# Graph attention layers, causal attention and routed top-2 experts in float32

A Trainium2 kernel in Tile, and a series of changes to it. Each change is traced through the code, then its result is given.

The kernel runs two graph-attention layers over 2708 nodes, a causal attention block after the first, and a top-2 mixture of eight experts after each. In `experts`, `gates` and `places` give every chosen (token, expert) pair a row in the DRAM tile `xs`, and GpSimd indirect DMAs copy token rows there; `fill` writes 128 padding rows behind each expert's last token. `slots` builds a table of 50 blocks, holding an expert and a first row each, and a software-pipelined loop fetches a block of 128 rows, runs that expert's three matrices on TensorE and accumulates the result into `acc` by indirect DMA. Engine order comes from dependency tracking on the tiles, with rotating buffers such as the four of tag `xt`.

## The inputs

The reference program's inputs, by name, type and shape:

~~~text
x: float32 [2708, 256]
adj: float32 [2708, 2708]
L0_gnn_weight: float32 [256, 256]
L0_gnn_conv_weight1: float32 [256, 1]
L0_gnn_conv_weight2: float32 [256, 1]
L0_gnn_bias: float32 [256]
L0_ffn_ln1_w: float32 [256]
L0_ffn_ln2_w: float32 [256]
L0_ffn_wq: float32 [256, 256]
L0_ffn_wk: float32 [128, 256]
L0_ffn_wv: float32 [128, 256]
L0_ffn_wo: float32 [256, 256]
L0_ffn_router_w: float32 [8, 256]
L0_ffn_w1: float32 [8, 682, 256]
L0_ffn_w2: float32 [8, 256, 682]
L0_ffn_w3: float32 [8, 682, 256]
L1_gnn_W: float32 [256, 256]
L1_gnn_b: float32 [256]
L1_gnn_S: float32 [512]
L1_ffn_router_w: float32 [8, 256]
L1_ffn_w1: float32 [8, 682, 256]
L1_ffn_w2: float32 [8, 256, 682]
L1_ffn_w3: float32 [8, 682, 256]
~~~

## The kernel

This version passes the check below.

~~~python
from contextlib import ExitStack
import numpy as np
import concourse.bass as bass
import concourse.tile as tile
from concourse import mybir
from concourse._compat import with_exitstack
from concourse.masks import make_causal_mask, make_identity
F32 = mybir.dt.float32
AF = mybir.ActivationFunctionType
ALU = mybir.AluOpType
AX = mybir.AxisListType
I32 = mybir.dt.int32
PE, SP = mybir.EngineType.PE, mybir.EngineType.SP
PSUM = bass.MemoryType.PSUM
P = 128
N = 2708
C = 256
KC = C // P
NT = (N + P - 1) // P
GW = 512
GROUPS = [(c, min(GW, N - c)) for c in range(0, N, GW)]
NH, NKV, HD = 4, 2, 64
NREP = NH // NKV
HA = HD + 1
NE = 8
HID = 682
NHC = (HID + P - 1) // P
HH = HID // 2
CAP = (NT + 1) * P
ROW = 268
NS = (2 * N + NE * (P - 1)) // P
NEG = -1e30
V_C1, V_C2, V_SS, V_SD, V_B1, V_LN1, V_LN2 = range(0, 14, 2)
def rows(t):
    return min(P, N - t * P)
def hid_rows(k):
    return min(P, HID - k * P)
@with_exitstack
def adj_ffn_kernel(ctx, tc, x, adj, vecs, bias_rows, tab, w_gnn0, w_gnn1, wqkv, wo,
                   r0, r1, w1_0, w3_0, w2_0, w1_1, w3_1, w2_1, out):
    nc = tc.nc
    const = ctx.enter_context(tc.tile_pool(name="const", bufs=1))
    resid = ctx.enter_context(tc.tile_pool(name="resid", bufs=1))
    small = ctx.enter_context(tc.tile_pool(name="small", bufs=4))
    rowp = ctx.enter_context(tc.tile_pool(name="rowp", bufs=3))
    XR = resid.tile([P, NT, ROW], F32, name="XR")
    nc.gpsimd.memset(XR[:, :, C + 1 + NE:], 0.0)
    vec = const.tile([P, 14], F32, name="vec")
    nc.scalar.dma_start(out=vec, in_=vecs)
    wg = []
    for i, w in enumerate((w_gnn0, w_gnn1)):
        wt = const.tile([P, KC, C], F32, name=f"wg{i}")
        nc.scalar.dma_start(out=wt, in_=w.rearrange("(k p) c -> p k c", p=P))
        wg.append(wt)
    brow = const.tile([P, 2, C], F32, name="brow")
    nc.scalar.dma_start(out=brow.rearrange("p a c -> p (a c)"), in_=bias_rows.to_broadcast([P, 2 * C]))
    rw = []
    for i, w in enumerate((r0, r1)):
        wt = const.tile([P, KC, NE], F32, name=f"rw{i}")
        nc.scalar.dma_start(out=wt, in_=w.rearrange("(k p) e -> p k e", p=P))
        rw.append(wt)
    ident = const.tile([P, P], F32, name="ident")
    make_identity(nc, ident)
    offdiag = const.tile([P, P], F32, name="offdiag")
    nc.vector.tensor_scalar(offdiag, ident, -1.0, 1.0, ALU.mult, ALU.add)
    mhalf = const.tile([P, 1], F32, name="mhalf")
    nc.gpsimd.memset(mhalf, -0.5)
    rev = const.tile([P, NE], F32, name="rev")
    nc.gpsimd.iota(rev, pattern=[[-1, NE]], base=NE, channel_multiplier=0,
                   allow_small_or_imprecise_dtypes=True)
    def ramp(name, shape, pattern, base=0, mult=0):
        t = const.tile(shape, F32, name=name)
        nc.gpsimd.iota(t, pattern=pattern, base=base, channel_multiplier=mult,
                       allow_small_or_imprecise_dtypes=True)
        return t
    pidx = ramp("pidx", [P, 1], [[0, 1]], 0, 1)
    part = ramp("part", [P, NE], [[CAP, NE]])
    eidx = ramp("eidx", [P, NE], [[1, NE]])
    steps = ramp("steps", [P, NT], [[P, NT]])
    sidx = ramp("sidx", [P, NS], [[1, NS]])
    upto = ramp("upto", [P, NE, NE], [[1, NE], [-1, NE]])
    nc.vector.tensor_scalar(upto, upto, 0.0, None, ALU.is_ge)
    tail = const.tile([P, 1], F32, name="tail")
    nc.vector.tensor_scalar(tail, pidx, float(rows(NT - 1)), None, ALU.is_lt)
    allones = const.tile([P, P], F32, name="allones")
    nc.gpsimd.memset(allones, 1.0)
    before = ramp("before", [P, P], [[1, P]], 0, -1)
    nc.vector.tensor_scalar(before, before, 0.0, None, ALU.is_gt)
    none = const.tile([P, ROW], F32, name="none")
    nc.gpsimd.memset(none, 0.0)
    nc.gpsimd.iota(none[:, C:C + 1].bitcast(I32), pattern=[[0, 1]], base=N, channel_multiplier=1)
    def power_mhalf(src, r, mul, eps):
        v = small.tile([P, 1], F32, tag="pv", name="pv")
        nc.vector.tensor_scalar(v[:r], src, mul, eps, ALU.mult, ALU.add)
        rs = small.tile([P, 1], F32, tag="prs", name="prs")
        nc.gpsimd.tensor_tensor(out=rs[:r], in0=v[:r], in1=mhalf[:r], op=ALU.pow)
        return rs
    def layernorm(dst, src, r):
        st = small.tile([P, nc.vector.BN_STATS_DIM], F32, tag="st", name="st")
        nc.vector.bn_stats(out=st[:r], in_=src)
        mv = small.tile([P, nc.vector.BN_AGGR_DIM], F32, tag="mv", name="mv")
        nc.vector.bn_aggr(out=mv[:r], in_=st[:r])
        rs = power_mhalf(mv[:r, 1:2], r, 1.0, 1e-5)
        nc.vector.tensor_scalar(dst, src, mv[:r, 0:1], rs[:r], ALU.subtract, ALU.mult)
    def rmsnorm(dst, src, r):
        sq = rowp.tile([P, C], F32, tag="sq", name="sq")
        ss = small.tile([P, 1], F32, tag="ss", name="ss")
        nc.vector.scalar_tensor_tensor(sq[:r], src, 1.0, src, ALU.mult, ALU.mult, accum_out=ss[:r])
        rs = power_mhalf(ss[:r], r, 1.0 / C, 1e-6)
        nc.vector.tensor_scalar(dst, src, rs[:r], None, ALU.mult)
    def transpose_row(dst, src, r, psum, weight=None):
        pt = psum.tile([P, KC, P], F32, tag="tr", name="pt")
        for k in range(KC):
            nc.tensor.transpose(pt[:, k, :r], src[:r, k * P:(k + 1) * P], ident[:r, :r])
        if weight is None:
            nc.scalar.copy(dst, pt[:, :, :r])
        else:
            for k in range(KC):
                nc.scalar.activation(dst[:, k, :], pt[:, k, :r], AF.Copy,
                                     scale=vec[:, weight + k:weight + k + 1])
    def whole(a, b):
        for t in range(0, NT - 1, 7):
            yield a[:, t:t + 7, :], b[t * P:(t + 7) * P, :].rearrange("(t p) c -> p t c", p=P)
        yield a[:rows(NT - 1), NT - 1, :], b[(NT - 1) * P:N, :]
    def load_x(pool, src, layer):
        X = pool.tile([P, NT, C], F32, name=f"X{layer}")
        nc.gpsimd.memset(X[:, NT - 1, :], 0.0)
        for a, b in whole(X, src):
            nc.sync.dma_start(out=a, in_=b)
        return X
    def gnn(X, layer):
        v_src, v_dst = ((V_C1, V_C2), (V_SS, V_SD))[layer]
        w = wg[layer]
        with ExitStack() as s:
            keep = s.enter_context(tc.tile_pool(name=f"gkeep{layer}", bufs=1))
            adjp = s.enter_context(tc.tile_pool(name=f"adjp{layer}", bufs=3))
            h = keep.tile([P, NT, C], F32, name=f"h{layer}")
            dst_row = keep.tile([P, N], F32, name=f"dst_row{layer}")
            src_col = keep.tile([P, NT], F32, name=f"src_col{layer}")
            def load_adj(t):
                a = adjp.tile([P, N], F32, tag="adj", name=f"adj{layer}_{t}")
                nc.sync.dma_start(out=a[:rows(t)], in_=adj[t * P:t * P + rows(t), :])
                return a
            ahead = [load_adj(t) for t in range(2)]
            with tc.tile_pool(name=f"gprep{layer}", bufs=1) as prep, \
                    tc.tile_pool(name=f"gps{layer}", bufs=2, space=PSUM) as ps:
                xnT = prep.tile([P, KC, N], F32, name="xnT")
                hT = prep.tile([P, KC, N], F32, name="hT")
                vb = prep.tile([P, KC, P], F32, name="vb")
                for k in range(KC):
                    nc.vector.tensor_copy(vb[:, k, :], vec[:, v_dst + k:v_dst + k + 1].to_broadcast([P, P]))
                for t in range(NT):
                    r = rows(t)
                    xn = rowp.tile([P, C], F32, tag="xn", name="xn")
                    layernorm(xn[:r], X[:r, t, :], r)
                    transpose_row(xnT[:, :, t * P:t * P + r], xn, r, ps)
                psc = ps.tile([P, NT], F32, tag="psc", name="psc", bufs=1)
                for c0, wd in GROUPS:
                    for co in range(KC):
                        ph = ps.tile([P, GW], F32, tag="ph", name="ph")
                        for k in range(KC):
                            nc.tensor.matmul(ph[:, :wd], w[:, k, co * P:(co + 1) * P], xnT[:, k, c0:c0 + wd],
                                             start=(k == 0), stop=(k == KC - 1))
                        if layer == 0:
                            nc.scalar.copy(hT[:, co, c0:c0 + wd], ph[:, :wd])
                        else:
                            nc.scalar.activation(hT[:, co, c0:c0 + wd], ph[:, :wd], AF.Identity,
                                                 bias=vec[:, V_B1 + co:V_B1 + co + 1])
                    for t in range(c0 // P, (c0 + wd + P - 1) // P):
                        r = rows(t)
                        pn = ps.tile([P, C], F32, tag="pn", name="pn", bufs=1)
                        for k in range(KC):
                            nc.tensor.matmul(pn[:r], xnT[:, k, t * P:t * P + r], w[:, k, :],
                                             start=(k == 0), stop=(k == KC - 1))
                        if layer == 0:
                            nc.vector.tensor_copy(h[:r, t, :], pn[:r])
                        else:
                            nc.vector.tensor_tensor(h[:r, t, :], pn[:r], brow[:r, 1, :], ALU.add)
                        for k in range(KC):
                            nc.tensor.matmul(psc[:r, t:t + 1], hT[:, k, t * P:t * P + r],
                                             vec[:, v_src + k:v_src + k + 1],
                                             start=(k == 0), stop=(k == KC - 1))
                    pb = ps.tile([P, GW], F32, tag="pb", name="pb", bufs=1)
                    for k in range(KC):
                        nc.tensor.matmul(pb[:, :wd], vb[:, k, :], hT[:, k, c0:c0 + wd],
                                         start=(k == 0), stop=(k == KC - 1))
                    nc.vector.tensor_copy(dst_row[:, c0:c0 + wd], pb[:, :wd])
                nc.vector.tensor_copy(src_col[:, :NT - 1], psc[:, :NT - 1])
                r = rows(NT - 1)
                nc.vector.tensor_copy(src_col[:r, NT - 1:], psc[:r, NT - 1:])
            with tc.tile_pool(name=f"gwork{layer}", bufs=3) as work, \
                    tc.tile_pool(name=f"gpt{layer}", bufs=4) as ptp, \
                    tc.tile_pool(name=f"gps2{layer}", bufs=3, space=PSUM) as ps, \
                    tc.tile_pool(name=f"gpo{layer}", bufs=2, space=PSUM) as pso:
                def softmax_row(t, a):
                    r = rows(t)
                    u = work.tile([P, N], F32, tag="u", name=f"u{layer}_{t}")
                    nc.scalar.activation(u[:r], dst_row[:r], AF.Identity, bias=src_col[:r, t:t + 1])
                    slope = 0.2 if layer == 0 else 0.01
                    nc.vector.scalar_tensor_tensor(u[:r], u[:r], slope, u[:r], ALU.mult, ALU.max)
                    if layer == 1:
                        nc.vector.tensor_scalar(a[:r], a[:r], 0.0, NEG, ALU.is_equal, ALU.mult)
                        nc.vector.tensor_tensor(a[:r, t * P:t * P + r], a[:r, t * P:t * P + r],
                                                offdiag[:r, :r], ALU.mult)
                    nc.vector.tensor_tensor(u[:r], u[:r], a[:r], ALU.add)
                    nm = small.tile([P, 1], F32, tag="nm", name="nm")
                    nc.vector.tensor_reduce(nm[:r], u[:r], AX.X, ALU.max, negate=True)
                    sm = small.tile([P, 1], F32, tag="sm", name="sm")
                    nc.scalar.activation(u[:r], u[:r], AF.Exp, bias=nm[:r], accum_out=sm[:r])
                    ri = small.tile([P, 1], F32, tag="ri", name="ri")
                    nc.vector.reciprocal(ri[:r], sm[:r])
                    if layer == 1:
                        nc.vector.tensor_scalar(ri[:r], ri[:r], -1.0, None, ALU.mult)
                    return u, ri
                def aggregate(t, u):
                    r = rows(t)
                    po = pso.tile([P, C], F32, tag="po", name="po")
                    def product(j0, pT):
                        for j in range(j0, min(j0 + 4, NT)):
                            nc.tensor.matmul(po[:r], pT[:rows(j), j - j0, :r], h[:rows(j), j, :],
                                             start=(j == 0), stop=(j == NT - 1))
                    last = None
                    for b, j0 in enumerate(range(0, NT, 4)):
                        js = range(j0, min(j0 + 4, NT))
                        pt = ps.tile([P, 4, P], F32, tag="pt", name="pt")
                        pT = ptp.tile([P, 4, P], F32, tag="pT", name="pT")
                        for j in js:
                            nc.tensor.transpose(pt[:rows(j), j - j0, :r], u[:r, j * P:j * P + rows(j)],
                                                ident[:r, :r])
                        full = sum(rows(j) == P for j in js)
                        if b % 2:
                            nc.vector.tensor_copy(pT[:, :full, :r], pt[:, :full, :r])
                        else:
                            nc.scalar.copy(pT[:, :full, :r], pt[:, :full, :r])
                        if full < len(js):
                            q = rows(NT - 1)
                            nc.vector.tensor_copy(pT[:q, full, :r], pt[:q, full, :r])
                        if last is not None:
                            product(*last)
                        last = (j0, pT)
                    product(*last)
                    return po
                def finish(t, po, ri):
                    r = rows(t)
                    xt = X[:r, t, :]
                    if layer == 0:
                        nc.vector.scalar_tensor_tensor(xt, po[:r], ri[:r], xt, ALU.mult, ALU.add)
                        nc.gpsimd.tensor_tensor(out=xt, in0=xt, in1=brow[:r, 0, :], op=ALU.add)
                    else:
                        z = rowp.tile([P, C], F32, tag="z", name="z")
                        nc.vector.tensor_scalar(z[:r], po[:r], ri[:r], 88.0, ALU.mult, ALU.min)
                        nc.scalar.activation(z[:r], z[:r], AF.Exp)
                        nc.vector.tensor_scalar(z[:r], z[:r], 1.0, None, ALU.add)
                        nc.vector.reciprocal(z[:r], z[:r])
                        nc.gpsimd.tensor_tensor(out=xt, in0=xt, in1=z[:r], op=ALU.add)
                nxt = softmax_row(0, ahead[0])
                for t in range(NT):
                    cur = nxt
                    if t + 2 < NT:
                        ahead.append(load_adj(t + 2))
                    if t + 1 < NT:
                        nxt = softmax_row(t + 1, ahead[t + 1])
                    po = aggregate(t, cur[0])
                    finish(t, po, cur[1])
    def attention(X, XB):
        with ExitStack() as s:
            ap = s.enter_context(tc.tile_pool(name="attn", bufs=1))
            qT = ap.tile([HA, NT, NH, P], F32, name="qT")
            kT = ap.tile([HA, NKV, N], F32, name="kT")
            V = ap.tile([P, NT, NKV, HA], F32, name="V")
            wo_sb = ap.tile([HA, NH, C], F32, name="wo_sb")
            nc.vector.memset(wo_sb[0:1], 0.0)
            nc.scalar.dma_start(out=wo_sb[1:HA], in_=wo.rearrange("(h d) c -> d h c", d=HD))
            ones = ap.tile([1, HA], F32, name="ones")
            nc.vector.memset(ones, 1.0)
            cmask = ap.tile([P, P], F32, name="cmask")
            make_causal_mask(nc, cmask, mask_val=NEG)
            cmaskT = ap.tile([P, P], F32, name="cmaskT")
            nc.gpsimd.memset(cmaskT, 0.0)
            nc.gpsimd.affine_select(out=cmaskT, in_=cmaskT, compare_op=ALU.is_ge, fill=NEG, base=0,
                                    pattern=[[1, P]], channel_multiplier=-1)
            nc.vector.memset(qT[:, NT - 1, :, :], 0.0)
            nc.vector.memset(V[:, :, :, 0:1], 1.0)
            with tc.tile_pool(name="af", bufs=2) as af, \
                    tc.tile_pool(name="afp", bufs=1, space=PSUM) as afp, \
                    tc.tile_pool(name="afs", bufs=3, space=PSUM) as afs:
                tb = af.tile([P, NT, 2 * HD], F32, name="tb", bufs=1)
                nc.scalar.dma_start(out=tb, in_=tab.rearrange("p (t d) -> p t d", t=NT))
                wq_sb = af.tile([P, KC, 2 * C], F32, name="wq_sb", bufs=1)
                nc.scalar.dma_start(out=wq_sb, in_=wqkv.rearrange("(k p) d -> p k d", p=P))
                def front(t):
                    r = rows(t)
                    layernorm(XB[:r, t, :], X[:r, t, :], r)
                    hn = rowp.tile([P, C], F32, tag="xn", name="hn")
                    rmsnorm(hn[:r], XB[:r, t, :], r)
                    hT = af.tile([P, KC, P], F32, tag="hT", name="hTt")
                    transpose_row(hT[:, :, :r], hn, r, afp, V_LN1)
                    pq = afp.tile([P, 2 * C], F32, tag="qkv", name="pq")
                    for k in range(KC):
                        nc.tensor.matmul(pq[:r], hT[:, k, :r], wq_sb[:, k, :],
                                         start=(k == 0), stop=(k == KC - 1))
                    nqk = NH + NKV
                    z = pq[:r, :nqk * HD].rearrange("p (h d) -> p h d", d=HD)
                    half = HD // 2
                    def over(a, b):
                        return tb[:r, t, a:b].unsqueeze(1).to_broadcast([r, nqk, b - a])
                    ra = af.tile([P, nqk, HD], F32, tag="ra", name="ra")
                    rb = af.tile([P, nqk, HD], F32, tag="rb", name="rb")
                    nc.vector.tensor_tensor(ra[:r], z, over(0, HD), ALU.mult)
                    nc.vector.tensor_tensor(rb[:r, :, :half], z[:, :, half:], over(HD, HD + half), ALU.mult)
                    nc.vector.tensor_tensor(rb[:r, :, half:], z[:, :, :half], over(HD + half, 2 * HD), ALU.mult)
                    nc.scalar.copy(V[:r, t, :, 1:], pq[:r, nqk * HD:].rearrange("p (h d) -> p h d", d=HD))
                    qk = af.tile([P, nqk, HA], F32, tag="qk", name="qk")
                    nc.gpsimd.memset(qk[:, :NH, 0:1], 0.0)
                    nc.gpsimd.memset(qk[:, NH:, 0:1], 1.0)
                    nc.gpsimd.tensor_tensor(out=qk[:r, :, 1:], in0=ra[:r], in1=rb[:r], op=ALU.add)
                    pqT = afp.tile([HA, NH, P], F32, tag="pqT", name="pqT")
                    for i in range(NH):
                        nc.tensor.transpose(pqT[:, i, :r], qk[:r, i, :], ident[:r, :r])
                    nc.scalar.copy(qT[:, t, :, :r], pqT[:, :, :r])
                    pkT = afp.tile([HA, NKV, P], F32, tag="pkT", name="pkT")
                    for i in range(NKV):
                        nc.tensor.transpose(pkT[:, i, :r], qk[:r, NH + i, :], ident[:r, :r])
                    nc.scalar.copy(kT[:, :, t * P:t * P + r], pkT[:, :, :r])
                def row_max(t):
                    r = rows(t)
                    end = t * P + r
                    chunks = [(c, min(GW, end - c)) for c in range(0, end, GW)]
                    mx = small.tile([P, NH, len(GROUPS)], F32, tag="mx", name="mx")
                    for i in range(NH):
                        for n, (c0, wd) in enumerate(chunks):
                            sc = afs.tile([P, GW], F32, tag="sc", name="sc")
                            nc.tensor.matmul(sc[:r, :wd], qT[:, t, i, :r], kT[:, i // NREP, c0:c0 + wd],
                                             start=True, stop=True)
                            if c0 + wd == end:
                                d = sc[:r, wd - r:wd]
                                nc.vector.tensor_tensor(d, d, cmask[:r, :r], ALU.add)
                            nc.vector.tensor_reduce(mx[:r, i, n:n + 1], sc[:r, :wd], AX.X, ALU.max)
                    nm = small.tile([P, NH], F32, tag="nmh", name="nmh")
                    nc.vector.tensor_reduce(nm[:r], mx[:r, :, :len(chunks)], AX.X, ALU.max, negate=True)
                    pm = afp.tile([1, NH, P], F32, tag="pm", name="pm")
                    for i in range(NH):
                        nc.tensor.transpose(pm[:, i, :r], nm[:r, i:i + 1], ident[:r, :r])
                    nc.vector.tensor_copy(qT[0:1, t, :, :r], pm[:, :, :r])
                for t in range(NT):
                    front(t)
                    if t:
                        row_max(t - 1)
                row_max(NT - 1)
            with tc.tile_pool(name="ab", bufs=2) as ab, \
                    tc.tile_pool(name="abe", bufs=4) as abe, \
                    tc.tile_pool(name="abs", bufs=3, space=PSUM) as abs_, \
                    tc.tile_pool(name="abo", bufs=2, space=PSUM) as abo, \
                    tc.tile_pool(name="abm", bufs=1, space=PSUM) as abm:
                W2 = NREP * P
                for t0 in range(0, NT, 2):
                    yT = ab.tile([HA, NKV, 2, NREP, P], F32, tag="yT", name="yT")
                    for g in range(NKV):
                        o = abo.tile([HA, 2 * W2], F32, tag="o", name="o")
                        nb = t0 + 2
                        def value(sb, e):
                            nc.tensor.matmul(o, V[:rows(sb), sb, g, :], e[:rows(sb)],
                                             start=(sb == 0), stop=(sb == nb - 1))
                        last = None
                        for sb in range(nb):
                            r = rows(sb)
                            c0 = W2 if sb == t0 + 1 else 0
                            heads = qT[:, t0 + (sb == t0 + 1):t0 + 2, g * NREP:(g + 1) * NREP, :]
                            st = abs_.tile([P, 2 * W2], F32, tag="st", name="stt")
                            nc.tensor.matmul(st[:r, c0:], kT[:, g, sb * P:sb * P + r], heads,
                                             start=True, stop=True)
                            if sb >= t0:
                                d = st[:r, c0:c0 + W2].rearrange("p (h c) -> p h c", h=NREP)
                                nc.vector.tensor_tensor(
                                    d, d, cmaskT[:r].unsqueeze(1).to_broadcast([r, NREP, P]), ALU.add)
                            e = abe.tile([P, 2 * W2], F32, tag="e", name="e")
                            if c0:
                                nc.gpsimd.memset(e[:r, :c0], 0.0)
                            nc.scalar.activation(e[:r, c0:], st[:r, c0:], AF.Exp, scale=1.0 / HD ** 0.5)
                            if last is not None:
                                value(*last)
                            last = (sb, e)
                        value(*last)
                        osb = ab.tile([HA, 2 * W2], F32, tag="osb", name="osb")
                        nc.scalar.copy(osb, o)
                        ri = ab.tile([1, 2 * W2], F32, tag="rio", name="rio")
                        nc.vector.reciprocal(ri, osb[0:1])
                        bc = abm.tile([HA, 2 * W2], F32, tag="bc", name="bc")
                        nc.tensor.matmul(bc, ones, ri, start=True, stop=True)
                        nc.vector.tensor_tensor(yT[:, g].rearrange("d j h c -> d (j h c)"), osb, bc, ALU.mult)
                    for j in range(2):
                        t = t0 + j
                        r = rows(t)
                        pw = abm.tile([P, C], F32, tag="pw", name="pw", bufs=2)
                        for i in range(NH):
                            nc.tensor.matmul(pw[:r], yT[:, i // NREP, j, i % NREP, :r], wo_sb[:, i, :],
                                             start=(i == 0), stop=(i == NH - 1))
                        nc.vector.tensor_tensor(XB[:r, t, :], pw[:r], XB[:r, t, :], ALU.add)
                        nc.gpsimd.tensor_tensor(out=X[:r, t, :], in0=X[:r, t, :], in1=XB[:r, t, :], op=ALU.add)
    def gates(pool, lg):
        def wide():
            return pool.tile([P, NT, NE], F32, tag="wide", name="gw", bufs=10)
        def narrow():
            return pool.tile([P, NT], F32, tag="narrow", name="gn", bufs=8)
        def over(a):
            return a.unsqueeze(2).to_broadcast([P, NT, NE])
        tt, red = nc.vector.tensor_tensor, nc.vector.tensor_reduce
        revb = rev.unsqueeze(1).to_broadcast([P, NT, NE])
        m = narrow()
        red(m, lg, AX.X, ALU.max)
        p = wide()
        tt(p, lg, over(m), ALU.subtract)
        nc.scalar.activation(p, p, AF.Exp)
        sm = narrow()
        red(sm, p, AX.X, ALU.add)
        nc.vector.reciprocal(sm, sm)
        tt(p, p, over(sm), ALU.mult)
        def best(q):
            top = narrow()
            red(top, q, AX.X, ALU.max)
            at = wide()
            tt(at, q, over(top), ALU.is_equal)
            tt(at, at, revb, ALU.mult)
            first = narrow()
            red(first, at, AX.X, ALU.max)
            hot = wide()
            tt(hot, revb, over(first), ALU.is_equal)
            return top, hot
        p1, hot1 = best(p)
        rest = wide()
        nc.vector.scalar_tensor_tensor(rest, hot1, -2.0, p, ALU.mult, ALU.add)
        p2, hot2 = best(rest)
        den = narrow()
        tt(den, p1, p2, ALU.add)
        nc.vector.tensor_scalar(den, den, 1e-9, None, ALU.add)
        nc.vector.reciprocal(den, den)
        g = wide()
        tt(g, hot1, hot2, ALU.add)
        tt(g, g, p, ALU.mult)
        tt(g, g, over(den), ALU.mult)
        for hot in (hot1, hot2):
            nc.vector.tensor_scalar(hot[:, NT - 1, :], hot[:, NT - 1, :], tail, None, ALU.mult)
        return g, hot1, hot2
    def places(pool, ps, xr, hot1, hot2):
        tt, red = nc.vector.tensor_tensor, nc.vector.tensor_reduce
        hot = pool.tile([P, NT, NE], F32, name="hot")
        tt(hot, hot1, hot2, ALU.add)
        flat = hot.rearrange("p t e -> p (t e)")
        pr = ps.tile([P, NT, NE], F32, tag="pr", name="pr", bufs=1)
        nc.tensor.matmul(pr.rearrange("p t e -> p (t e)"), before, flat, start=True, stop=True)
        pc = ps.tile([P, NT, NE], F32, tag="pc", name="pc", bufs=1)
        nc.tensor.matmul(pc.rearrange("p t e -> p (t e)"), allones, flat, start=True, stop=True)
        run = pool.tile([P, NT, NE], F32, tag="run", name="run", bufs=2)
        nc.vector.tensor_copy(run, pc)
        step = 1
        while step < NT:
            nxt = pool.tile([P, NT, NE], F32, tag="run", name="run", bufs=2)
            nc.vector.tensor_copy(nxt[:, :step], run[:, :step])
            tt(nxt[:, step:], run[:, step:], run[:, :NT - step], ALU.add)
            run = nxt
            step *= 2
        rank = pool.tile([P, NT, NE], F32, name="rank")
        tt(rank, pr, part.unsqueeze(1).to_broadcast([P, NT, NE]), ALU.add)
        tt(rank[:, 1:], rank[:, 1:], run[:, :NT - 1], ALU.add)
        pos = []
        for i, h in enumerate((hot1, hot2)):
            tt(h, h, rank, ALU.mult)
            pf = pool.tile([P, NT], F32, name=f"pf{i}")
            red(pf, h, AX.X, ALU.add)
            pi = pool.tile([P, NT], I32, name=f"pi{i}")
            nc.vector.tensor_copy(pi, pf)
            pos.append(pi)
        return pos, run[:, NT - 1, :]
    def slots(keep, pool, cnt):
        tt, red = nc.vector.tensor_tensor, nc.vector.tensor_reduce
        def tile3(a, b, name):
            return pool.tile([P, a, b], F32, tag=name, name=name)
        full = tile3(NE, NT, "full")
        tt(full, cnt.unsqueeze(2).to_broadcast([P, NE, NT]),
           steps.unsqueeze(1).to_broadcast([P, NE, NT]), ALU.is_gt)
        nb = pool.tile([P, NE], F32, name="nb")
        red(nb, full, AX.X, ALU.add)
        lower = tile3(NE, NE, "lower")
        tt(lower, nb.unsqueeze(1).to_broadcast([P, NE, NE]), upto, ALU.mult)
        incl = pool.tile([P, NE], F32, name="incl")
        red(incl, lower, AX.X, ALU.add)
        past = tile3(NS, NE - 1, "past")
        tt(past, incl[:, :NE - 1].unsqueeze(1).to_broadcast([P, NS, NE - 1]),
           sidx.unsqueeze(2).to_broadcast([P, NS, NE - 1]), ALU.is_le)
        ex = pool.tile([P, NS], F32, name="ex")
        red(ex, past, AX.X, ALU.add)
        tt(past, past, nb[:, :NE - 1].unsqueeze(1).to_broadcast([P, NS, NE - 1]), ALU.mult)
        j = pool.tile([P, NS], F32, name="jrow")
        red(j, past, AX.X, ALU.add)
        tt(j, sidx, j, ALU.subtract)
        own = keep.tile([P, NS, NE], F32, name="own")
        tt(own, ex.unsqueeze(2).to_broadcast([P, NS, NE]),
           eidx.unsqueeze(1).to_broadcast([P, NS, NE]), ALU.is_equal)
        end = pool.tile([P, 1], F32, name="end")
        nc.vector.tensor_scalar(end, cnt[:, NE - 1:], float((NE - 1) * CAP), None, ALU.add)
        nc.vector.tensor_scalar(j, j, float(P), None, ALU.mult)
        row = pool.tile([P, NS], F32, name="rowf")
        nc.vector.scalar_tensor_tensor(row, ex, float(CAP), j, ALU.mult, ALU.add)
        nc.vector.tensor_scalar(row, row, end, None, ALU.min)
        tab = keep.tile([P, 2, NS], I32, name="stab")
        nc.vector.tensor_copy(tab[:, 0, :], ex)
        nc.vector.tensor_copy(tab[:, 1, :], row)
        return tab, own
    def fill(pool, cnt, xs):
        at = pool.tile([P, NE], F32, name="at")
        nc.vector.tensor_tensor(at, cnt, part, ALU.add)
        nc.vector.tensor_scalar(at, at, pidx, None, ALU.add)
        ai = pool.tile([P, NE], I32, name="ai")
        nc.vector.tensor_copy(ai, at)
        for e in range(NE):
            nc.gpsimd.indirect_dma_start(
                out=xs[:, :], out_offset=bass.IndirectOffsetOnAxis(ap=ai[:, e:e + 1], axis=0),
                in_=none, in_offset=None)
    def experts(layer, XB, w1, w3, w2, xs, acc):
        with ExitStack() as s:
            keep = s.enter_context(tc.tile_pool(name=f"ekeep{layer}", bufs=1))
            w1s = keep.tile([P, NE, KC, HID], F32, name="w1s")
            w3s = keep.tile([P, NE, KC, HID], F32, name="w3s")
            w2s = keep.tile([P, NE, NHC, C], F32, name="w2s")
            cut = (NHC - 1) * P
            for e in range(NE):
                nc.sync.dma_start(out=w1s[:, e], in_=w1[:, e, :].rearrange("(k p) h -> p k h", p=P))
                nc.sync.dma_start(out=w3s[:, e], in_=w3[:, e, :].rearrange("(k p) h -> p k h", p=P))
                nc.sync.dma_start(out=w2s[:, e, :NHC - 1, :],
                                  in_=w2[e, :cut, :].rearrange("(k p) c -> p k c", p=P))
                nc.sync.dma_start(out=w2s[:HID - cut, e, NHC - 1, :], in_=w2[e, cut:, :])
            with tc.tile_pool(name=f"route{layer}", bufs=1) as rp, \
                    tc.tile_pool(name=f"fps{layer}", bufs=2, space=PSUM) as ps:
                xr = XR
                nc.gpsimd.iota(xr[:, :, C:C + 1].bitcast(I32), pattern=[[P, NT], [0, 1]], base=0,
                               channel_multiplier=1)
                pg = ps.tile([P, NT, NE], F32, tag="pg", name="pg", bufs=1)
                for t in range(NT):
                    if layer == 0:
                        rmsnorm(xr[:, t, :C], XB[:, t, :], P)
                    xT = rowp.tile([P, KC, P], F32, tag="xT", name="xT")
                    transpose_row(xT, xr[:, t, :], P, ps, V_LN2 if layer == 0 else None)
                    for k in range(KC):
                        nc.tensor.matmul(pg[:, t, :], xT[:, k, :], rw[layer][:, k, :],
                                         start=(k == 0), stop=(k == KC - 1))
                lg = rp.tile([P, NT, NE], F32, name="lg")
                nc.vector.tensor_copy(lg, pg)
                g, hot1, hot2 = gates(rp, lg)
                nc.vector.tensor_copy(xr[:, :, C + 1:C + 1 + NE], g)
                pos, cnt = places(rp, ps, xr, hot1, hot2)
                for t in range(NT):
                    r = rows(t)
                    for p in pos:
                        nc.gpsimd.indirect_dma_start(
                            out=xs[:, :], out_offset=bass.IndirectOffsetOnAxis(ap=p[:r, t:t + 1], axis=0),
                            in_=xr[:r, t, :], in_offset=None)
                fill(rp, cnt, xs)
                tab, own = slots(keep, rp, cnt)
            with tc.tile_pool(name=f"slot{layer}", bufs=2) as sp, \
                    tc.tile_pool(name=f"fpu{layer}", bufs=2, space=PSUM) as pu, \
                    tc.tile_pool(name=f"fpt{layer}", bufs=1, space=PSUM) as pt_:
                def fetch(k):
                    row = nc.values_load(tab[0:1, 1, k:k + 1], engines=[SP], min_val=0,
                                         max_val=NE * CAP - P,
                                         skip_runtime_bounds_check_because="the table is clamped")
                    xt = sp.tile([P, ROW], F32, tag="xt", name="xt", bufs=4)
                    nc.sync.dma_start(out=xt, in_=xs[bass.ds(row, P), :])
                    return xt
                def front(k, xt):
                    gk = sp.tile([P, 1], F32, tag="gk", name="gk", bufs=4)
                    gj = sp.tile([P, NE], F32, tag="gj", name="gj")
                    nc.vector.scalar_tensor_tensor(gj, own[:, k, :], 1.0, xt[:, C + 1:C + 1 + NE],
                                                   ALU.mult, ALU.mult, accum_out=gk)
                    xT = sp.tile([P, KC, P], F32, tag="xT", name="xTs")
                    transpose_row(xT, xt, P, pt_, V_LN2 if layer == 0 else None)
                    return xT, gk, xt[:, C:C + 1].bitcast(I32)
                def up(h, w, xT, hid):
                    a, b = h * HH, (h + 1) * HH
                    pp = []
                    for i, wi in enumerate((w1s, w3s)):
                        p = pu.tile([P, HH], F32, tag=f"p{i}", name="pup")
                        for c in range(KC):
                            nc.tensor.matmul(p, xT[:, c, :], wi[:, bass.ds(w, 1), c, a:b],
                                             start=(c == 0), stop=(c == KC - 1))
                        pp.append(p)
                    sl = sp.tile([P, HH], F32, tag="sl", name="sl")
                    nc.scalar.activation(sl, pp[0], AF.Silu)
                    nc.vector.tensor_tensor(hid[:, a:b], sl, pp[1], ALU.mult)
                def turn(hid):
                    hT = sp.tile([P, NHC, P], F32, tag="hT", name="hT")
                    for g in range(2):
                        pt = pt_.tile([P, 3, P], F32, tag="ph", name="ph", bufs=2)
                        for i in range(3):
                            n = 3 * g + i
                            nc.tensor.transpose(pt[:hid_rows(n), i, :], hid[:, n * P:n * P + hid_rows(n)], ident)
                        copy = nc.scalar.copy if g else nc.vector.tensor_copy
                        if g:
                            nc.scalar.copy(hT[:, 3:5, :], pt[:, 0:2, :])
                            nc.scalar.copy(hT[:HID - cut, 5, :], pt[:HID - cut, 2, :])
                        else:
                            nc.vector.tensor_copy(hT[:, 0:3, :], pt)
                    return hT
                def down(w, hT, gk, idx):
                    y = pt_.tile([P, C], F32, tag="y", name="y")
                    for n in range(NHC):
                        q = hid_rows(n)
                        nc.tensor.matmul(y, hT[:q, n, :], w2s[:q, bass.ds(w, 1), n, :],
                                         start=(n == 0), stop=(n == NHC - 1))
                    ys = sp.tile([P, C], F32, tag="ys", name="ys", bufs=3)
                    nc.vector.tensor_scalar(ys, y, gk, None, ALU.mult)
                    nc.gpsimd.indirect_dma_start(
                        out=acc[:, :], out_offset=bass.IndirectOffsetOnAxis(ap=idx, axis=0),
                        in_=ys, in_offset=None, compute_op=ALU.add)
                xt = [fetch(k) for k in range(2)]
                nxt = front(0, xt[0])
                last = None
                for k in range(NS):
                    if k + 2 < NS:
                        xt.append(fetch(k + 2))
                    w = nc.values_load(tab[0:1, 0, k:k + 1], engines=[PE], min_val=0, max_val=NE - 1,
                                       skip_runtime_bounds_check_because="the table is clamped")
                    xT, gk, idx = nxt
                    hid = sp.tile([P, HID], F32, tag="hid", name="hid")
                    up(0, w, xT, hid)
                    hT = turn(last[1]) if last is not None else None
                    up(1, w, xT, hid)
                    if k + 1 < NS:
                        nxt = front(k + 1, xt[k + 1])
                    if last is not None:
                        down(last[0], hT, *last[2:])
                    last = (w, hid, gk, idx)
                hT = turn(last[1])
                down(last[0], hT, *last[2:])
    dram = ctx.enter_context(tc.tile_pool(name="dram", bufs=1, space=bass.MemoryType.DRAM))
    xs = [dram.tile([NE * CAP, ROW], F32, name=f"xs{i}") for i in range(2)]
    acc = [dram.tile([N + P, C], F32, name=f"acc{i}") for i in range(2)]
    with tc.tile_pool(name="x0", bufs=1) as xp:
        X = load_x(xp, x, 0)
        gnn(X, 0)
        nc.gpsimd.memset(XR[:, NT - 1, :], 0.0)
        attention(X, XR[:, :, :C])
        for a, b in whole(X, acc[0]):
            nc.sync.dma_start(out=b, in_=a)
    experts(0, XR[:, :, :C], w1_0, w3_0, w2_0, xs[0], acc[0])
    with tc.tile_pool(name="x1", bufs=1) as xp:
        X = load_x(xp, acc[0], 1)
        gnn(X, 1)
        for a, b in whole(X, acc[1]):
            nc.sync.dma_start(out=b, in_=a)
        for t in range(NT):
            layernorm(XR[:, t, :C], X[:, t, :], P)
    experts(1, None, w1_1, w3_1, w2_1, xs[1], acc[1])
    nc.sync.dma_start(out=out.rearrange("n c -> (n c)").rearrange("(p f) -> p f", p=P),
                      in_=acc[1][:N, :].rearrange("n c -> (n c)").rearrange("(p f) -> p f", p=P))
def _rope_table():
    inv = 1.0 / 10000.0 ** (np.arange(0, HD, 2, dtype=np.float32) / HD)
    f = np.outer(np.arange(NT * P, dtype=np.float32), inv).astype(np.float32)
    c, s = np.cos(f), np.sin(f)
    tab = np.concatenate([c, c, -s, s], axis=1).astype(np.float32)
    return np.ascontiguousarray(tab.reshape(NT, P, 2 * HD).transpose(1, 0, 2).reshape(P, -1))
def kernel(**inputs):
    import concourse.bacc as bacc
    from concourse.bass_utils import run_bass_kernel_spmd
    a = {k: np.asarray(v) for k, v in inputs.items()}
    def col(v):
        return v.reshape(KC, P).T
    S = a["L1_gnn_S"]
    arrays = {
        "x": a["x"],
        "adj": a["adj"],
        "vecs": np.concatenate([
            col(a["L0_gnn_conv_weight1"]), col(a["L0_gnn_conv_weight2"]), col(S[:C]), col(S[C:]),
            col(a["L1_gnn_b"]), col(a["L0_ffn_ln1_w"]), col(a["L0_ffn_ln2_w"])], axis=1),
        "bias_rows": np.concatenate([a["L0_gnn_bias"], a["L1_gnn_b"]])[None, :],
        "tab": _rope_table(),
        "w_gnn0": a["L0_gnn_weight"],
        "w_gnn1": a["L1_gnn_W"].T,
        "wqkv": np.concatenate([a["L0_ffn_wq"], a["L0_ffn_wk"], a["L0_ffn_wv"]], axis=0).T,
        "wo": a["L0_ffn_wo"].T,
        "r0": a["L0_ffn_router_w"].T,
        "r1": a["L1_ffn_router_w"].T,
    }
    for i in range(2):
        for n in ("w1", "w3"):
            arrays[f"{n}_{i}"] = a[f"L{i}_ffn_{n}"].transpose(2, 0, 1)
        arrays[f"w2_{i}"] = a[f"L{i}_ffn_w2"].transpose(0, 2, 1)
    arrays = {f"in_{k}": np.ascontiguousarray(v) for k, v in arrays.items()}
    nc = bacc.Bacc("TRN2", target_bir_lowering=False, num_devices=1)
    args = {k[3:]: nc.dram_tensor(k, v.shape, mybir.dt.from_np(v.dtype), kind="ExternalInput").ap()
            for k, v in arrays.items()}
    out = nc.dram_tensor("out", (N, C), F32, kind="ExternalOutput").ap()
    with tile.TileContext(nc) as tc:
        adj_ffn_kernel(tc, out=out, **args)
    r = run_bass_kernel_spmd(nc, [arrays], core_ids=[0])
    return r.results[0]["out"]
~~~

## The check

Each version is built for the chip and then run in the instruction-level simulator with its race detector on. The run must end, and the outputs must be finite and agree with the reference within bounds. A version can fail by a data race (a PSUM bank conflict among them), a semaphore race, a deadlock, NaN or inf, wrong values, a read of memory that it has not written, or a refusal by the build. The simulator fills memory that was never written with NaN and refuses most reads of bytes that still belong to an earlier tile. Tile gives a tile its slot at its first write; tiles of one tag take their slots in the order in which the code first writes them, while other ready work may be reordered; a deadlock over slots is found when the kernel is built.

## Change 1, to the kernel above

This one passes the check and is taken as given; a later change starts from it.

~~~diff
--- before.py
+++ after.py
@@ -10,6 +10,7 @@
 ALU = mybir.AluOpType
 AX = mybir.AxisListType
 I32 = mybir.dt.int32
+NEEDS = mybir.DependencyInfo(mybir.DependencyClass.Sync, mybir.DependencyReason.DATA)
 PE, SP = mybir.EngineType.PE, mybir.EngineType.SP
 PSUM = bass.MemoryType.PSUM
 P = 128
~~~

## Change 2, on top of change 1

~~~diff
--- before.py
+++ after.py
@@ -507,6 +507,17 @@
         nc.vector.tensor_copy(tab[:, 0, :], ex)
         nc.vector.tensor_copy(tab[:, 1, :], row)
         return tab, own
+    written = {}
+    def scatter(xs, at, src):
+        i = nc.gpsimd.indirect_dma_start(
+            out=xs[:, :], out_offset=bass.IndirectOffsetOnAxis(ap=at, axis=0), in_=src, in_offset=None)
+        key = xs.name
+        tc.declare_no_dep(i.ins, group=key, reason="every row is written once")
+        tc.add_to_no_dep_group(key, i.ins)
+        written.setdefault(key, []).append(i.ins.name)
+    def after_all(i, xs):
+        for name in written[xs.name]:
+            tc.add_manual_dep(i.ins, name, NEEDS, reason="reads what they wrote")
     def fill(pool, cnt, xs):
         at = pool.tile([P, NE], F32, name="at")
         nc.vector.tensor_tensor(at, cnt, part, ALU.add)
@@ -514,9 +525,7 @@
         ai = pool.tile([P, NE], I32, name="ai")
         nc.vector.tensor_copy(ai, at)
         for e in range(NE):
-            nc.gpsimd.indirect_dma_start(
-                out=xs[:, :], out_offset=bass.IndirectOffsetOnAxis(ap=ai[:, e:e + 1], axis=0),
-                in_=none, in_offset=None)
+            scatter(xs, ai[:, e:e + 1], none)
     def experts(layer, XB, w1, w3, w2, xs, acc):
         with ExitStack() as s:
             keep = s.enter_context(tc.tile_pool(name=f"ekeep{layer}", bufs=1))
@@ -552,9 +561,7 @@
                 for t in range(NT):
                     r = rows(t)
                     for p in pos:
-                        nc.gpsimd.indirect_dma_start(
-                            out=xs[:, :], out_offset=bass.IndirectOffsetOnAxis(ap=p[:r, t:t + 1], axis=0),
-                            in_=xr[:r, t, :], in_offset=None)
+                        scatter(xs, p[:r, t:t + 1], xr[:r, t, :])
                 fill(rp, cnt, xs)
                 tab, own = slots(keep, rp, cnt)
             with tc.tile_pool(name=f"slot{layer}", bufs=2) as sp, \
~~~

The change issues the indirect DMAs into `xs` through a new `scatter`, which puts them in a no-dependency group and records their names, and defines `after_all`. Two things are to be checked: whether the rows of `xs` named by `pos` and by `ai` are all distinct, and whether each load of `xs` in `fetch` waits for every `scatter` whose rows it reads.

`gates` subtracts 2.0 from the first choice before `best(rest)`, so a token's two experts differ. In `places`, `rank` is `CAP` times the expert plus the number of earlier tokens sent there, so an expert with count c uses rows 0 to c-1 of its region once each. `ai` continues with c + p, p from 0 to 127. Since c is at most 2708, the last row is 2835, below `CAP` = 23 * 128 = 2944. The rows of the 44 token DMAs and the 8 of `fill` are therefore all distinct, and their mutual order carries nothing.

Only `scatter` calls `declare_no_dep` and `add_to_no_dep_group`, each with its own DMA. The load in `fetch` is handed to neither, so its read of `xs[bass.ds(row, P), :]` keeps a tracked read-after-write edge on `xs`. Such a wait covers landed data, because the full 16 counts arrive only then (the Trainium skill, "DMA: Bandwidth & Descriptors"). The writers of `xr`, `none`, `pos` and `ai` are outside the group as well, so each `scatter` still waits for its inputs.

Verdict: it passes the check.

Result: the version passed the check.

## Change 3, on top of change 2

~~~diff
--- before.py
+++ after.py
@@ -572,7 +572,7 @@
                                          max_val=NE * CAP - P,
                                          skip_runtime_bounds_check_because="the table is clamped")
                     xt = sp.tile([P, ROW], F32, tag="xt", name="xt", bufs=4)
-                    nc.sync.dma_start(out=xt, in_=xs[bass.ds(row, P), :])
+                    after_all(nc.sync.dma_start(out=xt, in_=xs[bass.ds(row, P), :]), xs)
                     return xt
                 def front(k, xt):
                     gk = sp.tile([P, 1], F32, tag="gk", name="gk", bufs=4)
~~~

The change passes the load of `xs` in `fetch` to `after_all`, which adds a `NEEDS` dependency on every instruction recorded in `written`. Two things are to be checked: whether `written[xs.name]` names every scatter into that layer's `xs` when `fetch` is traced, and whether the edge from `add_manual_dep` makes the load wait until those DMAs have landed.

Inside `experts`, the token loop runs `scatter` for 22 values of `t` and two entries of `pos`, then `fill(rp, cnt, xs)` runs it 8 times. `fetch` is first called later, in `xt = [fetch(k) for k in range(2)]`. By then `written[xs.name]` holds 44 + 8 = 52 names. The two layers use tiles named `xs0` and `xs1`, so neither list contains the other layer's DMAs, and the list is complete at each of the 50 loads.

`add_manual_dep(i.ins, name, NEEDS, ...)` draws its edge from the load to an earlier DMA, with class `Sync`, so a semaphore wait is placed on the load. A software-generated DMA posts one increment per engine after that engine's data, and 16 mean that all has landed (the Trainium skill, "DMA: Bandwidth & Descriptors"). No circle arises: the 52 DMAs read `xr`, `none`, `pos` and `ai`, none of which a load writes. The load is also outside the no-dependency group, so a tracked read-after-write edge on `xs` stays beside the added ones.

Verdict: it passes the check.

Result: the version passed the check.

## Change 4, on top of change 2

~~~diff
--- before.py
+++ after.py
@@ -485,15 +485,16 @@
         tt(lower, nb.unsqueeze(1).to_broadcast([P, NE, NE]), upto, ALU.mult)
         incl = pool.tile([P, NE], F32, name="incl")
         red(incl, lower, AX.X, ALU.add)
-        past = tile3(NS, NE - 1, "past")
-        tt(past, incl[:, :NE - 1].unsqueeze(1).to_broadcast([P, NS, NE - 1]),
-           sidx.unsqueeze(2).to_broadcast([P, NS, NE - 1]), ALU.is_le)
+        past = tile3(NS, NE, "past")
+        tt(past, incl.unsqueeze(1).to_broadcast([P, NS, NE]),
+           sidx.unsqueeze(2).to_broadcast([P, NS, NE]), ALU.is_le)
         ex = pool.tile([P, NS], F32, name="ex")
         red(ex, past, AX.X, ALU.add)
-        tt(past, past, nb[:, :NE - 1].unsqueeze(1).to_broadcast([P, NS, NE - 1]), ALU.mult)
+        tt(past, past, nb.unsqueeze(1).to_broadcast([P, NS, NE]), ALU.mult)
         j = pool.tile([P, NS], F32, name="jrow")
         red(j, past, AX.X, ALU.add)
         tt(j, sidx, j, ALU.subtract)
+        nc.vector.tensor_scalar(j, j, float(P), None, ALU.mult)
         own = keep.tile([P, NS, NE], F32, name="own")
         tt(own, ex.unsqueeze(2).to_broadcast([P, NS, NE]),
            eidx.unsqueeze(1).to_broadcast([P, NS, NE]), ALU.is_equal)
@@ -572,7 +573,7 @@
                                          max_val=NE * CAP - P,
                                          skip_runtime_bounds_check_because="the table is clamped")
                     xt = sp.tile([P, ROW], F32, tag="xt", name="xt", bufs=4)
-                    nc.sync.dma_start(out=xt, in_=xs[bass.ds(row, P), :])
+                    after_all(nc.sync.dma_start(out=xt, in_=xs[bass.ds(row, P), :]), xs)
                     return xt
                 def front(k, xt):
                     gk = sp.tile([P, 1], F32, tag="gk", name="gk", bufs=4)
~~~

The change widens `past` in `slots` to `NE` columns, adds a multiplication of `j` by `P` after the subtraction from `sidx`, and passes the load in `fetch` to `after_all`. Two things are to be checked: whether `ex` stays within the `NE - 1` bound of `values_load` for every slot, and whether `row` is the first row of each slot's block in `xs`.

`past` now has 8 columns, so `ex` counts every entry of `incl` that is at most `sidx`. On a slot behind the last block all eight comparisons hold and `ex` is 8, above `max_val=NE - 1`. That is a fault, but the 5416 choices need at least 43 blocks, so it can only concern slots 43 to 49. Their matmuls need an `xt` from a tag with 4 buffers, long after slot 1 was fetched.

`j` is multiplied by `float(P)` directly after the subtraction, and again by the line that already stood before `row`. Hence `row` is `ex` * 2944 plus the block number times 16384. Expert 0's second block, slot 1, gets row 16384. The clamp `end` is at least 7 * 2944 = 20608 and leaves it alone.

Row 16384 is offset 1664 in expert 5's region. Token rows and `fill` end there at its count plus 127; touching offset 1664 would take more than 1536 tokens, against an average of 677. `xs[0]` has no other writer, so the load in `fetch` reads 128 rows that were never written.

Verdict: it produces NaN or inf.

Result: the version produced NaN or inf.

~~~text
NonfiniteError: xs0_117 has 34304 nan elements, 100%
~~~

## Change 5, on top of change 2

~~~diff
--- before.py
+++ after.py
@@ -561,7 +561,9 @@
                 for t in range(NT):
                     r = rows(t)
                     for p in pos:
-                        scatter(xs, p[:r, t:t + 1], xr[:r, t, :])
+                        nc.gpsimd.indirect_dma_start(
+                            out=xs[:, :], out_offset=bass.IndirectOffsetOnAxis(ap=p[:r, t:t + 1], axis=0),
+                            in_=xr[:r, t, :], in_offset=None)
                 fill(rp, cnt, xs)
                 tab, own = slots(keep, rp, cnt)
             with tc.tile_pool(name=f"slot{layer}", bufs=2) as sp, \
@@ -572,7 +574,7 @@
                                          max_val=NE * CAP - P,
                                          skip_runtime_bounds_check_because="the table is clamped")
                     xt = sp.tile([P, ROW], F32, tag="xt", name="xt", bufs=4)
-                    nc.sync.dma_start(out=xt, in_=xs[bass.ds(row, P), :])
+                    after_all(nc.sync.dma_start(out=xt, in_=xs[bass.ds(row, P), :]), xs)
                     return xt
                 def front(k, xt):
                     gk = sp.tile([P, 1], F32, tag="gk", name="gk", bufs=4)
~~~

The change issues the token-row indirect DMAs into `xs` directly, leaves those of `fill` in `scatter`, and passes the load in `fetch` to `after_all`. Two things are to be checked: whether each load in `fetch` waits for the token-row DMAs, which `written` does not name, and whether the grouped DMAs of `fill` write only rows that no token-row DMA writes.

The 44 token-row DMAs each name `out=xs[:, :]` and join no group, so each is an ordinary tracked write and waits for the one before it. The load reads `xs[bass.ds(row, P), :]`, which lies inside that range, and so keeps a tracked read-after-write edge on `xs`. A second path exists: `written` names the 8 DMAs of `fill`, the only members of the group. Their waiver covers one another, while the first one's write-after-write edge on the token-row DMAs stays. Waiting for the 8 therefore also means waiting behind the 44.

For an expert with count c, `rank` gives token rows 0 to c-1 of its region, and `ai` gives c + p with p from 0 to 127. The ranges meet without overlapping. With c at most 2708 the highest offset is 2835, and regions are 2944 rows apart, so the eight `fill` DMAs are also disjoint from each other. Dropping the order among those eight changes no byte of `xs`.

Verdict: it passes the check.

Result: the version passed the check.

## Change 6, on top of change 2

~~~diff
--- before.py
+++ after.py
@@ -525,7 +525,9 @@
         ai = pool.tile([P, NE], I32, name="ai")
         nc.vector.tensor_copy(ai, at)
         for e in range(NE):
-            scatter(xs, ai[:, e:e + 1], none)
+            nc.gpsimd.indirect_dma_start(
+                out=xs[:, :], out_offset=bass.IndirectOffsetOnAxis(ap=ai[:, e:e + 1], axis=0),
+                in_=none, in_offset=None)
     def experts(layer, XB, w1, w3, w2, xs, acc):
         with ExitStack() as s:
             keep = s.enter_context(tc.tile_pool(name=f"ekeep{layer}", bufs=1))
@@ -572,7 +574,7 @@
                                          max_val=NE * CAP - P,
                                          skip_runtime_bounds_check_because="the table is clamped")
                     xt = sp.tile([P, ROW], F32, tag="xt", name="xt", bufs=4)
-                    nc.sync.dma_start(out=xt, in_=xs[bass.ds(row, P), :])
+                    after_all(nc.sync.dma_start(out=xt, in_=xs[bass.ds(row, P), :]), xs)
                     return xt
                 def front(k, xt):
                     gk = sp.tile([P, 1], F32, tag="gk", name="gk", bufs=4)
~~~

The change issues the indirect DMAs of `fill` directly, leaves the token-row ones in `scatter`, and passes the load in `fetch` to `after_all`. Two things are to be checked: whether `written[xs.name]` names every token-row DMA whose rows `fetch` reads, and whether each load in `fetch` also waits for the DMAs of `fill`, which `written` does not name.

The token loop calls `scatter` for 22 tiles and two entries of `pos`, so `written[xs.name]` has 44 names before `fetch` is first called. Each name is a DMA whose rows an expert's blocks can contain, and `after_all` gives every load a `NEEDS` edge to all 44. Their rows differ, since `rank` adds the count of earlier tokens to `CAP` times the expert; they may land in any order among themselves.

A block starting at j * 128 with j * 128 < c can read as far as offset c + 126, and a clamped `row` reads c to c + 127 of expert 7, so loads do need `fill`. Its 8 DMAs are outside the group and each writes `out=xs[:, :]`. Each one therefore keeps its write-after-write edge on the write before it, which for all but the first is the previous `fill` DMA. The load is no member either, and its tracked read-after-write edge on `xs` reaches the last of the eight, behind which the other seven have finished, while the `NEEDS` edges cover the 44. Every row read is written and landed.

Verdict: it passes the check.

Result: the version passed the check.
